# A change to a kernel

A Trainium2 kernel in Tile for eight cores. Each change is traced through the code before it is run; then its result is given, and at the end why.

## The inputs

From the reference program:

~~~python
kernel_name = 'mk_conv_preact_d2_conv_nchw512_8159a9'
_drawn_inputs = setup_float32
def setup_float32(seed: int = 0):
    np.random.seed(seed)
    _w = jnp.asarray
    def _rec_inputs():
        import jax
        import jax.numpy as jnp
        _gk = jax.random.key(0)
        x = -0.0005207 + 1.001 * jax.random.normal(jax.random.fold_in(_gk, 1), (1, 512, 64, 64), jnp.float32)
        return x
    x = _rec_inputs()
    def _L0_conv_setup():
        import jax, jax.numpy as jnp
        import numpy as np
        HEADS = 8
        def _conv1x1(x, w, gain):
            return jnp.einsum('bcxy,oc->boxy', x, w * gain)
        key = jax.random.key(0)
        ks = jax.random.split(key, 5)
        B, C, H, W = (1, 512, 64, 64)
        dim_inner = 512
        fmap = jax.random.normal(ks[0], (B, C, H, W), jnp.float32)
        wq = jax.random.normal(ks[1], (dim_inner, C), jnp.float32)
        wk = jax.random.normal(ks[2], (dim_inner, C), jnp.float32)
        wv = jax.random.normal(ks[3], (dim_inner, C), jnp.float32)
        wo = jax.random.normal(ks[4], (C, dim_inner), jnp.float32)
        return {'fmap': fmap, 'wq': wq, 'wk': wk, 'wv': wv, 'wo': wo}
    _L0_conv_all = _L0_conv_setup()
    _L0_conv_in = {k: v for k, v in _L0_conv_all.items() if k in ('wq', 'wk', 'wv', 'wo', )}
    del _L0_conv_all
    def _L1_conv_setup():
        import jax, jax.numpy as jnp
        import numpy as np
        SCOPE = 63
        IN_CHANNELS = 512
        DAMP = 0.12
        STD = 8.0
        def _mexican_hat(scope, damping, std):
            x = jnp.arange(scope, dtype=jnp.float32) - (scope - 1) / 2.0
            norm = damping * (2.0 / (jnp.sqrt(3.0 * std) * np.pi ** 0.25))
            k = norm * (1.0 - (x / std) ** 2) * jnp.exp(-x ** 2 / (2.0 * std ** 2))
            return k[None, None, :]
        def _pad_roll(k, in_channels, scope):
            pad_left = (in_channels - scope) // 2
            pad_right = in_channels - scope - pad_left
            padded = jnp.concatenate([jnp.zeros((pad_left,), k.dtype), k, jnp.zeros((pad_right,), k.dtype)])
            return jnp.roll(padded, in_channels // 2 + 1)
        key = jax.random.key(0)
        activations = jax.random.normal(key, (32, IN_CHANNELS, 56, 56), dtype=jnp.float32)
        inhibition_filter = _mexican_hat(SCOPE, DAMP, STD)
        return {'activations': activations, 'inhibition_filter': inhibition_filter}
    _L1_conv_all = _L1_conv_setup()
    _L1_conv_in = {k: v for k, v in _L1_conv_all.items() if k in ('inhibition_filter', )}
    del _L1_conv_all
    return {
        "x": x,
        "L0_conv_wq": _L0_conv_in["wq"],
        "L0_conv_wk": _L0_conv_in["wk"],
        "L0_conv_wv": _L0_conv_in["wv"],
        "L0_conv_wo": _L0_conv_in["wo"],
        "L1_conv_inhibition_filter": _L1_conv_in["inhibition_filter"],
    }
def setup_float32(seed=0):
    import zlib
    import numpy as np
    out = dict(_drawn_inputs(seed))
    spreads = {}
    factors = {}
    for name, (base, spread) in spreads.items():
        noise = np.random.default_rng([zlib.crc32(name.encode()), seed]).standard_normal(out[name].shape)
        drawn = base * np.exp(spread * noise) if base else spread * noise
        out[name] = jnp.asarray(drawn.astype(out[name].dtype))
    for name, factor in factors.items():
        out[name] = (out[name] * factor).astype(out[name].dtype)
    return out
def setup_inputs():
    return {k: jnp.asarray(v).astype(jnp.bfloat16) for k, v in setup_float32(0).items()}
~~~

## The kernel

This version passes the check below. Parts that the changes do not touch are left out, as marked.

~~~python
import numpy as np
import ml_dtypes
from concourse import mybir, bass
from concourse.kernels.custom_comms.operand import get_peer_info
from concourse.libnrt import ArmIdentity
BF = mybir.dt.bfloat16
F32 = mybir.dt.float32
ALL = [list(range(8))]
AF = mybir.ActivationFunctionType
ALU = mybir.AluOpType
AX = mybir.AxisListType
ET = mybir.EngineType
GAIN = 1.0 / float(np.sqrt(512.0))
EPS = 1e-5
NT = 8
SAFE = 200.0
CORE = ("core_a", "core_b", "hbm")
def input_shard_spec():
    return {
        "L0_conv_wq": (CORE, None),
        "L0_conv_wk": (CORE, None),
        "L0_conv_wv": (CORE, None),
    }
_PA = {}
def _logical_to_pa(l):
    if not _PA:
        for k in range(128):
            a = ArmIdentity(k, n=128)
            _PA[a.logical] = a.pa
    return _PA[l]
def _consts():
    p = np.arange(128)
    g1 = (p[:, None] // 32 == np.arange(4)[None, :]) / 32.0
# ... lines 34 to 43 left out
def kernel(tc, ins, outs):
    nc = tc.nc
    x = ins["x"].rearrange("b c h w -> (b c) (h w)")
    of = outs[0].rearrange("b c h w -> (b c) (h w)")
    wq, wk, wv, wo = (ins["L0_conv_" + n] for n in ("wq", "wk", "wv", "wo"))
# ... lines 49 to 52 left out
    with (
        tc.sbuf_pool(name="sb", bufs=1) as sb,
        tc.sbuf_pool(name="pp", bufs=28) as pp,
        tc.sbuf_pool(name="wk", bufs=2) as wkp,
        tc.tile_pool(name="dr", bufs=1, space=bass.MemoryType.DRAM) as dr,
# ... lines 58 to 60 left out
    ):
        ct = sb.tile([128, 276], F32, name="ct")
        G1, K8, Q32 = ct[:, 0:4], ct[0:32, 4:12], ct[0:32, 12:140]
        GM2, SEL2 = ct[:, 140:148], ct[0:8, 148:276]
        sel8 = sb.tile([8, 1024], BF, name="sel8")
        ident = sb.tile([128, 128], BF, name="ident")
        wqk_sb = sb.tile([128, 512], BF, name="wqk_sb")
        wv_sb = sb.tile([64, 512], BF, name="wv_sb")
        wo_sb = sb.tile([128, 4, 512], BF, name="wo_sb")
        woT = sb.tile([64, 8, 512], BF, name="woT")
        xs = sb.tile([128, 2048], BF, name="xs")
        xbig = sb.tile([128, NT * 2048], BF, name="xbig")
        xt = [xbig[:, t * 2048:(t + 1) * 2048].rearrange("p (k f) -> p k f", k=4) for t in range(NT)]
        big = [xbig[:, m * 4096:(m + 1) * 4096].rearrange("p (r f) -> p r f", r=8) for m in range(4)]
        xres = sb.tile([128, 4, 512], BF, name="xres")
        wT = sb.tile([128, 4, 192], BF, name="wT")
        wS = sb.tile([128, 4, 192], BF, name="wS")
        bv = sb.tile([64, 1], F32, name="bv")
        epsg = sb.tile([128, 1], F32, name="epsg")
        nbqk = sb.tile([128, 1], F32, name="nbqk")
        fr2 = sb.tile([128, 512], BF, name="fr2")
        gate = dr.tile([1, 2], F32, name="gate")
        qTa = sb.tile([128, NT * 512], BF, name="qTa")
        qT = [qTa[:, t * 512:(t + 1) * 512] for t in range(NT)]
        slowT = sb.tile([64, NT * 512], BF, name="slowT")
        um = sb.tile([128, 256], mybir.dt.uint8, name="um")
        zero = sb.tile([128, 256], BF, name="zero")
        oh8 = sb.tile([64, 8, 8], F32, name="oh8")
        mx = sb.tile([128, NT, 8], F32, name="mx")
        flag = sb.tile([1, 1], mybir.dt.int32, name="flag")
        Vr = sb.tile([128, 32, 64], BF, name="Vr")
        AAr = sb.tile([8, 512], F32, name="AAr")
        AAh = [sb.tile([8, 2, 2, 128], BF, name=f"AAh{i}") for i in range(3)]
        kTa = sb.tile([128, NT, 256], BF, name="kTa")
        kT = [kTa[:, t, :].rearrange("p (g j) -> p g j", g=2) for t in range(NT)]
        Vpa = sb.tile([128, NT * 4, 65], BF, name="Vpa")
        Vp = [Vpa[:, t * 4:(t + 1) * 4, :] for t in range(NT)]
        oTa = sb.tile([64, NT * 512], BF, name="oTa")
        oT = [oTa[:, t * 512:(t + 1) * 512] for t in range(NT)]
        rx = [sb.tile([64, 8, 64], BF, name=f"rx{t}") for t in range(NT)]
        x2 = sb.tile([128, 4, 512], F32, name="x2")
        x2b = xs[:].rearrange("p (k f) -> p k f", k=4)
        Ts = sb.tile([128, 4, 384], BF, name="Ts")
        own = wo_sb
        ones2 = sb.tile([128, 2], BF, name="ones2")
        fr = sb.tile([128, 512], BF, name="fr")
        Tt = sb.tile([128, 384], BF, name="Tt")
        scr = dr.tile([128, 512], BF, name="scr")
        gst = sb.tile([32, 2], F32, name="gst")
        gmine = sb.tile([4, 2], F32, name="gmine")
        gst2 = sb.tile([8, 8, 8], F32, name="gst2")
        gmine2 = sb.tile([8, 8], F32, name="gmine2")
        s12 = sb.tile([128, NT, 4, 2], F32, name="s12")
        s12p = sb.tile([128, 4, 2], F32, name="s12p")
        epst = sb.tile([128, 1], F32, name="epst")
        with tc.collective(replica_groups=ALL, shared_outs=[gst[:], gst2[:]] + [r[:] for r in rx] + [xbig[:]],
# ... lines 117 to 120 left out
            with tc.manual_schedule(engines={ET.PE, ET.Activation, ET.DVE, ET.SP, ET.Pool}):
# ... lines 122 to 142 left out
                def load_chunk(t, ks=range(4)):
                    for k in ks:
                        nc.sync.dma_start(out=xt[t][:, k, :].rearrange("p (c u) -> p c u", c=8), in_=xk[t, :, k])
                load_chunk(0, (0, 1, 2))
                warm = ps_s.tile([128, 2, 512], F32, name="warm", tag="S")
                def warm_pe(n, wide=512):
                    for _ in range(n):
                        nc.tensor.matmul(warm[:, 0, 0:wide], fr[:, 0:128], fr[:, 0:wide], start=True, stop=True)
                warm_pe(8)
                pw = ps_m.tile([128, 4, 128], BF, name="pw", tag="misc")
                pv = ps_m.tile([128, 4, 64], BF, name="pv", tag="misc")
# ... lines 154 to 156 left out
                st1 = wkp.tile([128, 4, 6], F32, name="st1")
                mv1 = wkp.tile([128, 2], F32, name="mv1")
# ... lines 159 to 162 left out
                pg = ps_m.tile([128, 512], F32, name="pg", tag="misc")
# ... lines 164 to 189 left out
                def var_of(ms, tag):
                    var = wkp.tile([128, 4], F32, name="var" + tag)
                    m2 = wkp.tile([128, 4], F32, name="m2" + tag)
                    nc.vector.tensor_tensor(m2[:], ms[:, :, 0], ms[:, :, 0], ALU.mult)
                    nc.vector.tensor_tensor(var[:], ms[:, :, 1], m2[:], ALU.subtract)
                    nc.vector.tensor_scalar_max(var[:], var[:], 0.0)
                    return var, m2
                gk = wkp.tile([32, 4, 2], F32, name="gk")
                nc.vector.tensor_tensor(gk[:], K8.rearrange("g (k s) -> g k s", s=2),
                                        gst[:].unsqueeze(1).broadcast_to([32, 4, 2]), ALU.mult)
                pg2 = ps_m.tile([128, 512], F32, name="pg2", tag="misc")
                nc.tensor.matmul(pg2[:, 0:8], Q32, gk[:].rearrange("g k s -> g (k s)"), start=True, stop=True)
                warm_pe(5)
                ms1 = sb.tile([128, 4, 2], F32, name="ms1")
                nc.vector.tensor_copy(ms1[:].rearrange("p k s -> p (k s)"), pg2[:, 0:8])
                var1, lv1 = var_of(ms1, "1")
                r1 = sb.tile([128, 4], F32, name="r1")
                nc.scalar.activation(lv1[:], var1[:], AF.Ln, bias=epsg[:], scale=512.0)
                nc.scalar.activation(r1[:], lv1[:], AF.Exp, scale=-0.5)
                mh = sb.tile([128, 4, 2], BF, name="mh")
                nc.vector.tensor_copy(mh[:, :, 0], ms1[:, :, 0])
                nc.vector.tensor_tensor(mh[:, :, 1], ms1[:, :, 0], mh[:, :, 0], ALU.subtract)
                pq0 = [ps_m.tile([128, 512], F32, name=f"pq0{h}", tag="misc") for h in range(2)]
                pb = ps_s.tile([128, 2, 512], F32, name="pb", tag="S")[:, 0, :]
# ... lines 214 to 219 left out
                for k in range(4):
                    nc.tensor.matmul(pb[0:64, 4:6], wS[:, k, 128:192], mh[:, k, :], start=False, stop=(k == 3),
                                     skip_group_check=True)
                nc.vector.tensor_reduce(nbqk[:], pb[:, 0:2], AX.X, ALU.add, negate=True)
                def qkv_pieces(t):
                    box = {}
                    def qk_mm():
                        if t < 2:
                            ph_ = pq0
                            if t == 1:
                                ph_ = [ps_m.tile([128, 512], F32, name=f"pq1{h}", tag="misc") for h in range(2)]
                                for h in range(2):
                                    for k in range(4):
                                        nc.tensor.matmul(ph_[h][:, 0:256], wS[:, k, 0:128],
                                                         xt[1][:, k, h * 256:(h + 1) * 256], start=(k == 0), stop=(k == 3))
                            q0 = qT[t][0:64, :].rearrange("d (h j) -> d h j", h=2)
                            q1 = qT[t][64:128, :].rearrange("d (h j) -> d h j", h=2)
                            nq, nk = nbqk[0:64, :], nbqk[64:128, :]
                            pa_, pb_ = ph_
                            nc.vector.tensor_scalar(q0[:, 0], pa_[0:64, 0:256], nq, None, ALU.add)
                            nc.scalar.activation(q0[:, 1], pb_[0:64, 0:256], AF.Identity, bias=nq)
                            nc.vector.tensor_scalar(kT[t][0:64, 0], pa_[64:128, 0:128], nk, None, ALU.add)
                            nc.scalar.activation(kT[t][0:64, 1], pb_[64:128, 0:128], AF.Identity, bias=nk)
                            nc.vector.tensor_scalar(kT[t][64:128, 0], pa_[64:128, 128:256], nk, None, ALU.add)
                            nc.scalar.activation(kT[t][64:128, 1], pb_[64:128, 128:256], AF.Identity, bias=nk)
                            nc.vector.tensor_copy(q1[:, 0], q0[:, 0])
                            nc.vector.tensor_copy(q1[:, 1], q0[:, 1])
                            if t == 0:
                                nc.vector.tensor_reduce(bv[:], pb[0:64, 4:6], AX.X, ALU.add)
                                warm_pe(5)
                        else:
                            p = ps_m.tile([128, 512], F32, name="pqk", tag="misc")
                            for k in range(4):
                                nc.tensor.matmul(p[:], wS[:, k, 0:128], xt[t][:, k, :], start=(k == 0), stop=(k == 3))
                            pk = p[64:128, :].rearrange("p (a b j) -> p a b j", b=2, j=128)
                            nc.vector.tensor_scalar(qT[t][0:64, :], p[0:64, :], nbqk[0:64, :], None, ALU.add)
                            nc.vector.tensor_scalar(kT[t][0:64], pk[:, :, 0, :], nbqk[64:128, :], None, ALU.add)
                            nc.vector.tensor_scalar(kT[t][64:128], pk[:, :, 1, :], nbqk[64:128, :], None, ALU.add)
                            nc.vector.tensor_copy(qT[t][64:128, :], qT[t][0:64, :])
                        box["qs"] = wkp.tile([64, 512], BF, name="qsq", bufs=3)
                        nc.vector.tensor_tensor(box["qs"][:], qT[t][0:64, :], qT[t][0:64, :], ALU.mult)
                        box["ks"] = wkp.tile([128, 2, 128], BF, name="ksq", bufs=3)
                        nc.gpsimd.tensor_tensor(box["ks"][:], kT[t], kT[t], ALU.mult)
                    def v_mm():
                        v = ps_m.tile([128, 512], F32, name="pvv", tag="misc")
                        for jb in range(4):
                            for k in range(4):
                                nc.tensor.matmul(v[:, jb * 64:(jb + 1) * 64], xt[t][:, k, jb * 128:(jb + 1) * 128],
                                                 wS[:, k, 128:192], start=(jb == 0 and k == 0), stop=(k == 3),
                                                 skip_group_check=True)
                        nc.vector.tensor_copy(Vr[:, 4 * t:4 * t + 4, :], v[:, 0:256].rearrange("p (j d) -> p j d", d=64))
                    def aa_mm():
                        v = ps_m.tile([128, 8], F32, name="paa8", tag="misc")
                        for jb in range(4):
                            nc.tensor.matmul(v[:, jb:jb + 1], box["qs"][:, jb * 128:(jb + 1) * 128],
                                             ones2[0:64, 0:1], start=(jb == 0), stop=True, skip_group_check=True)
                        for g in range(2):
                            nc.tensor.matmul(v[:, 4 + 2 * g:6 + 2 * g], box["ks"][:, g, :], ones2[:],
                                             start=False, stop=True, skip_group_check=True)
                        w = wkp.tile([128, 4], F32, name="wj", bufs=3)
                        nc.scalar.activation(w[:], v[:, 0:4], AF.Exp, scale=-0.125)
                        nc.vector.tensor_copy(mx[:, t, :], v[:])
                        nc.gpsimd.tensor_tensor(Vp[t][:, :, 0:64], Vr[:, 4 * t:4 * t + 4, :],
                                                w[:].unsqueeze(2).broadcast_to([128, 4, 64]), ALU.mult)
                        nc.gpsimd.tensor_copy(Vp[t][:, :, 64], w[:])
                    return [(1050, qk_mm), (550, v_mm), (220, aa_mm)]
                P = {}
                acc = {}
                def QK(b, t, g):
                    s = ps_s.tile([128, 2, 512], F32, name="S", tag="S")
                    for h in range(2):
                        r = slice(64 * h, 64 * h + 64)
                        nc.tensor.matmul(s[:, h, :], kT[t][r, g, :], qT[b][r, :], start=True, stop=True)
                    pt = pp.tile([128, 2, 512], BF, name="P", tag="P")
                    nc.scalar.activation(pt[:], s[:], AF.Exp, scale=0.25)
                    P[(b, t, g)] = pt
                def AV(b, t, g):
                    if b not in acc:
                        acc[b] = [ps_a.tile([128, 512], F32, name=f"acc{h}", tag=f"acc{h}") for h in range(2)]
                    pt = P.pop((b, t, g))
                    first = (t == 0 and g == 0)
                    last = (t == NT - 1 and g == 1)
                    for e in range(2):
                        jb = 2 * g + e
                        for i in range(4):
                            if b == NT - 1:
                                nc.tensor.matmul(acc[b][0][:, i * 65:(i + 1) * 65], pt[:, e, i * 128:(i + 1) * 128],
                                                 Vp[t][:, jb, :], start=(first and e == 0 and i == 0),
                                                 stop=(last and e == 1), skip_group_check=True)
                                continue
                            for h in range(2):
                                r = slice(64 * h, 64 * h + 64)
                                nc.tensor.matmul(acc[b][h][:, i * 65:(i + 1) * 65], pt[r, e, i * 128:(i + 1) * 128],
                                                 Vp[t][r, jb, :], start=(first and e == 0 and i == 0),
                                                 stop=(last and e == 1), skip_group_check=True)
                def finish(b):
                    a0, a1 = acc.pop(b)
                    if b == NT - 1:
                        so = a0[:, 0:260].rearrange("p (i d) -> p i d", d=65)
                    else:
                        so = wkp.tile([128, 4, 65], F32, name="so")[:]
                        sof = so.rearrange("p i d -> p (i d)")
                        nc.vector.tensor_copy(sof, a0[:, 0:260])
                        nc.vector.tensor_tensor(sof, sof, a1[:, 0:260], ALU.add)
                    rc = wkp.tile([128, 4], F32, name="rc")
                    nc.vector.reciprocal(rc[:], so[:, :, 64])
                    on = wkp.tile([128, 4, 64], BF, name="on")
                    nc.vector.tensor_tensor(on[:], so[:, :, 0:64], rc[:].unsqueeze(2).broadcast_to([128, 4, 64]), ALU.mult)
                    if b < 3:
                        nc.vector.copy_predicated(on[:].rearrange("p i d -> p (i d)"), um[:], zero[:])
                    def tr():
                        p = ps_m.tile([64, 512], BF, name="ptr", tag="misc")
                        for i in range(4):
                            nc.tensor.transpose(p[:, i * 128:(i + 1) * 128], on[:, i, :], ident[:])
                        nc.vector.scalar_tensor_tensor(oT[b], p[:], bv[:], slowT[:, b * 512:(b + 1) * 512],
                                                       ALU.subtract, ALU.add)
                        cc.remote_dma_broadcast_einops(rx[b][:], oT[b], remote_sem=s_a2a[b],
                                                       rearrange="R d (S u) -> S d R u")
                        cc.wait_inc(s_a2a[b], 16, acquire=[rx[b][:]])
                    return tr
                def proj_pieces(b):
                    box = {}
                    def part(m):
                        if m == 0:
                            box["p"] = ps_m.tile([128, 4, 64], F32, name="py", tag="misc")
                        for h in range(8):
                            nc.tensor.matmul(box["p"][:, m, :], woT[:, h, m * 128:(m + 1) * 128], rx[b][:, h, :],
                                             start=(m == 0 and h == 0), stop=(h == 7), skip_group_check=True)
                        if m == 3:
                            proj_end(b, box["p"])
                    return [lambda m=m: part(m) for m in range(4)]
                def proj_end(b, p):
                    sl = slice(b * 64, b * 64 + 64)
                    for m in range(4):
                        nc.vector.scalar_tensor_tensor(x2[:, m, sl], p[:, m, :], GAIN, xres[:, m, sl], ALU.mult, ALU.add,
                                                       accum_out=s12[:, b, m, 0:1])
                        jk = wkp.tile([128, 64], F32, name="junk", tag=f"junk{m}")
# ... lines 357 to 365 left out
                def wo_piece(m):
                    def f():
                        p = ps_m.tile([64, 8, 128], BF, name="pwo", tag="misc")
                        for h in range(8):
                            nc.tensor.transpose(p[:, h, :], wo_sb[:, m, h * 64:(h + 1) * 64], ident[:])
                        nc.vector.tensor_copy(woT[:, :, m * 128:(m + 1) * 128], p[:])
                    return (600, f, None)
                def range_flag():
                    mr = wkp.tile([128, 1], BF, name="mr")
                    nc.vector.tensor_reduce(mr[:], mx[:].rearrange("p t c -> p (t c)"), AX.X, ALU.max)
                    p = ps_m.tile([128, 512], F32, name="pfl", tag="misc")
                    nc.tensor.matmul(p[0:1, 0:128], mr[:], ident[:], start=True, stop=True)
                    m1 = wkp.tile([1, 1], F32, name="m1")
                    nc.vector.tensor_reduce(m1[:], p[0:1, 0:128], AX.X, ALU.max)
                    nc.vector.tensor_scalar(flag[:], m1[:], SAFE, None, ALU.is_le)
                def true_max_path():
                    safe = nc.values_load(flag[0:1, 0:1], engines=[ET.PE, ET.Activation, ET.DVE, ET.Pool, ET.SP], min_val=0, max_val=1)
                    with tc.If(safe == 0, preferred_fallthrough_block=True):
                        paa = ps_m.tile([8, 512], F32, name="paa", tag="misc")
                        for t in range(NT):
                            sq = wkp.tile([64, 512], F32, name="sqf")
# ... lines 387 to 394 left out
                        for e in range(2):
                            nc.vector.tensor_copy(oTa[:, e * 2048:(e + 1) * 2048],
                                                  kTa[64 * e:64 * e + 64].rearrange("p t j -> p (t j)"))
                        def logits(s, i, t):
                            for e in range(2):
                                nc.tensor.matmul(s[:, e, 0:256], qTa[0:64, bass.ds(i * 128, 128)],
                                                 oTa[:, bass.ds(t * 256 + e * 2048, 256)],
                                                 start=True, stop=False)
                                for n_, a in enumerate(AAh):
                                    nc.tensor.matmul(s[:, e, 0:256].rearrange("p (g j) -> p g j", g=2),
                                                     sel8[:, bass.ds(t * 128, 128)], a[:, :, e, :],
                                                     start=False, stop=(n_ == 2))
                        mc = wkp.tile([128, NT], F32, name="mc")
                        nm = wkp.tile([128, 1], F32, name="nm")
                        sums = wkp.tile([128, NT], F32, name="sums")
                        rs = wkp.tile([128, 1], F32, name="rs")
                        os_ = wkp.tile([128, 64], BF, name="os")
                        pt = wkp.tile([128, 2, 256], BF, name="pts")
                        pj = wkp.tile([128, 4, 128], BF, name="pjs")
                        with tc.For_i(0, 32, 1) as i:
                            with tc.For_i(0, NT, 1) as t:
                                s = ps_s.tile([128, 2, 512], F32, name="Ss", tag="S")
# ... lines 417 to 420 left out
                            ac = ps_m.tile([128, 64], F32, name="acs", tag="misc")
                            nc.tensor.matmul(ac[:], zero[:, 0:128], zero[:, 0:64], start=True, stop=False, skip_group_check=True)
                            with tc.For_i(0, NT, 1) as t:
                                s = ps_s.tile([128, 2, 512], F32, name="Ss", tag="S")
# ... lines 425 to 427 left out
                                pq = ps_m.tile([128, 4, 128], BF, name="pqs", tag="misc")
# ... lines 429 to 438 left out
                            po = ps_m.tile([64, 128], BF, name="pos", tag="misc")
# ... lines 440 to 452 left out
                fill = []
                for t in range(NT):
                    fill += [(c, f, (t, i)) for i, (c, f) in enumerate(qkv_pieces(t))]
                fill += [wo_piece(m) for m in range(4)]
                delayed = []
                guarded = []
                hold = [0]
                ran = set()
                step_of = {}
                popped_at = {}
                def fill_ready(n):
                    if not fill:
                        return False
                    key = fill[0][2]
                    if key is None:
                        return True
                    if key[1] == 2 and popped_at.get((key[0], 0), n) > n - 2:
                        return False
                    return key[0] <= steps_t(n) + 2
                def steps_t(n):
                    return max(steps[min(n, len(steps) - 1)][:2])
                def pop_fill(n):
                    c, f, key = fill.pop(0)
                    popped_at[key] = n
                    f()
                    ran.add(key)
                    return c
                def run_av(n):
                    b, t, g = avq.pop(0)
                    AV(b, t, g)
                    if t == NT - 1 and g == 1:
                        tr = finish(b)
                        delayed.append((n + 2, 300, tr))
                        for i_, f_ in enumerate(proj_pieces(b)):
                            delayed.append((n + 9 + i_, 320, f_))
                        hold[0] = n + 1
                pop_fill(-2)
                bud = 0
                guard_at = None
                for n, (b, t, g) in enumerate(steps):
                    while (max(b, t), 0) not in ran:
                        bud -= pop_fill(n)
                    if guard_at is None and (NT - 1, 2) in ran:
                        range_flag()
                        guard_at = n + 4
                    if guard_at == n:
                        true_max_path()
                        guarded.append(n)
                    QK(b, t, g)
                    step_of[(b, t, g)] = n
                    bud = min(bud + 620, 1400)
                    while bud > 0:
                        if delayed and delayed[0][0] <= n:
                            _, c, f = delayed.pop(0)
                            f()
                            bud -= c
                        elif fill_ready(n) and not (fill[0][2] is None and avq and step_of.get(avq[0], n) <= n - 12):
                            bud -= pop_fill(n)
                        elif avq and n >= hold[0] and step_of.get(avq[0], 10 ** 9) <= n - 2 and (avq[0][1], 2) in ran and (
                                guarded or avq[0] != (0, NT - 1, 1)):
                            run_av(n)
                            bud -= 300
                        else:
                            break
                n = len(steps)
                while avq:
                    run_av(n)
                wt2 = ps_s.tile([128, 2, 512], F32, name="wt2", tag="S")
                def warm2(n):
                    for _ in range(n):
                        nc.tensor.matmul(wt2[:, 0, :], fr[:, 0:128], fr[:], start=True, stop=True)
                for i, (_, _, f) in enumerate(delayed):
                    warm2(3 if i == 0 else 6 if i == 1 else 0)
                    f()
                warm2(2)
                ph = ps_m.tile([128, 512], F32, name="ph", tag="misc")
# ... lines 529 to 534 left out
                ph2 = ps_m.tile([128, 512], F32, name="ph2", tag="misc")
                nc.tensor.matmul(ph2[:, 0:64], SEL2, gst2[:].rearrange("g r f -> g (r f)"), start=True, stop=True)
                warm2(6)
                ms2 = sb.tile([128, 4, 2], F32, name="ms2")
# ... lines 539 to 541 left out
                r2 = sb.tile([128, 4], F32, name="r2")
                nc.scalar.activation(lv2[:], var2[:], AF.Ln, bias=epst[:])
                nc.scalar.activation(r2[:], lv2[:], AF.Exp, scale=-0.5)
                mb2 = sb.tile([128, 4], BF, name="mb2")
# ... lines 546 to 548 left out
                pbt = [ps_s.tile([128, 2, 512], F32, name=f"pbias{h}", tag="S") for h in range(2)]
                for m in range(4):
                    pc = ps_m.tile([128, 512], F32, name="pc", tag="misc")
# ... lines 552 to 559 left out
                for arm in tc.SwitchCoreId([ET.Pool, ET.SP], n=128):
# ... lines 561 to 567 left out
                    else:
                        cnt = 0
                        cc.wait_entry_barrier(synchronizes=[big[0]])
                        for q in range(1, 8):
                            info = get_peer_info(_logical_to_pa(arm.logical + q), arm.pa)
                            cnt += bin(info.peer_dma_mask).count("1")
                        def put_own(m):
                            nc.sync.dma_start(out=of[m * 128:(m + 1) * 128, 0:512], in_=own[:, m, :])
                        def put_big(m):
                            cc.wait_inc(s_out[m], cnt, acquire=[big[m]])
                            nc.sync.dma_start(out=of[m * 128:(m + 1) * 128, 512:4096],
                                              in_=big[m][:, 1:8, :].rearrange("p r f -> p (r f)"))
# ... lines 580 to 588 left out
~~~

## The check

Each version is built for the chip and then run in the instruction-level simulator with its race detector on. The run must end, and the outputs must be finite and agree with the reference within bounds. A version can fail by a data race, a semaphore race, a deadlock, NaN or inf, wrong values, a read of memory that it has not written, or a refusal by the build. The simulator fills memory that was never written with NaN and refuses most reads of bytes that still belong to an earlier tile. Tile gives a tile its slot at its first write; tiles of one tag take their slots in the order in which the code first writes them, while other ready work may be reordered; a deadlock over slots is found when the kernel is built.

## Change 1, to the kernel above

~~~diff
--- before.py
+++ after.py
@@ -52,7 +52,7 @@
     ident_d = nc.inline_tensor(np.eye(128).astype(ml_dtypes.bfloat16), name="constb")
     with (
         tc.sbuf_pool(name="sb", bufs=1) as sb,
-        tc.sbuf_pool(name="pp", bufs=28) as pp,
+        tc.sbuf_pool(name="pp", bufs=29) as pp,
         tc.sbuf_pool(name="wk", bufs=2) as wkp,
         tc.tile_pool(name="dr", bufs=1, space=bass.MemoryType.DRAM) as dr,
         tc.psum_pool(name="ps", bufs=2) as ps_s,
@@ -199,7 +199,7 @@
                                         gst[:].unsqueeze(1).broadcast_to([32, 4, 2]), ALU.mult)
                 pg2 = ps_m.tile([128, 512], F32, name="pg2", tag="misc")
                 nc.tensor.matmul(pg2[:, 0:8], Q32, gk[:].rearrange("g k s -> g (k s)"), start=True, stop=True)
-                warm_pe(5)
+                warm_pe(3)
                 ms1 = sb.tile([128, 4, 2], F32, name="ms1")
                 nc.vector.tensor_copy(ms1[:].rearrange("p k s -> p (k s)"), pg2[:, 0:8])
                 var1, lv1 = var_of(ms1, "1")
@@ -210,7 +210,8 @@
                 nc.vector.tensor_copy(mh[:, :, 0], ms1[:, :, 0])
                 nc.vector.tensor_tensor(mh[:, :, 1], ms1[:, :, 0], mh[:, :, 0], ALU.subtract)
                 pq0 = [ps_m.tile([128, 512], F32, name=f"pq0{h}", tag="misc") for h in range(2)]
-                pb = ps_s.tile([128, 2, 512], F32, name="pb", tag="S")[:, 0, :]
+                pbs = ps_s.tile([128, 2, 512], F32, name="pb", tag="S")
+                pb, pbv = pbs[:, 0, :], pbs[:, 1, :]
                 for k in range(4):
                     nc.vector.tensor_scalar(wS[:, k, :], wT[:, k, :], r1[:, k:k + 1], None, ALU.mult)
                     nc.tensor.matmul(pb[:, 0:2], wS[:, k, 0:128], mh[:, k, :], start=(k == 0), stop=(k == 3))
@@ -218,71 +219,71 @@
                         nc.tensor.matmul(pq0[h][:, 0:256], wS[:, k, 0:128], xt[0][:, k, h * 256:(h + 1) * 256],
                                          start=(k == 0), stop=(k == 3))
                 for k in range(4):
-                    nc.tensor.matmul(pb[0:64, 4:6], wS[:, k, 128:192], mh[:, k, :], start=False, stop=(k == 3),
-                                     skip_group_check=True)
+                    nc.tensor.matmul(pbv[0:64, 4:6], wS[:, k, 128:192], mh[:, k, :], start=(k == 0), stop=(k == 3))
                 nc.vector.tensor_reduce(nbqk[:], pb[:, 0:2], AX.X, ALU.add, negate=True)
                 def qkv_pieces(t):
                     box = {}
-                    def qk_mm():
-                        if t < 2:
-                            ph_ = pq0
-                            if t == 1:
-                                ph_ = [ps_m.tile([128, 512], F32, name=f"pq1{h}", tag="misc") for h in range(2)]
-                                for h in range(2):
-                                    for k in range(4):
-                                        nc.tensor.matmul(ph_[h][:, 0:256], wS[:, k, 0:128],
-                                                         xt[1][:, k, h * 256:(h + 1) * 256], start=(k == 0), stop=(k == 3))
+                    def qk_mm(half=1):
+                        if t == 0:
                             q0 = qT[t][0:64, :].rearrange("d (h j) -> d h j", h=2)
                             q1 = qT[t][64:128, :].rearrange("d (h j) -> d h j", h=2)
                             nq, nk = nbqk[0:64, :], nbqk[64:128, :]
-                            pa_, pb_ = ph_
+                            pa_, pb_ = pq0
                             nc.vector.tensor_scalar(q0[:, 0], pa_[0:64, 0:256], nq, None, ALU.add)
                             nc.scalar.activation(q0[:, 1], pb_[0:64, 0:256], AF.Identity, bias=nq)
                             nc.vector.tensor_scalar(kT[t][0:64, 0], pa_[64:128, 0:128], nk, None, ALU.add)
+                            nc.scalar.activation(q1[:, 1], pb_[0:64, 0:256], AF.Identity, bias=nq)
+                            nc.vector.tensor_copy(q1[:, 0], q0[:, 0])
+                            nc.vector.tensor_scalar(kT[t][64:128, 0], pa_[64:128, 128:256], nk, None, ALU.add)
                             nc.scalar.activation(kT[t][0:64, 1], pb_[64:128, 0:128], AF.Identity, bias=nk)
-                            nc.vector.tensor_scalar(kT[t][64:128, 0], pa_[64:128, 128:256], nk, None, ALU.add)
                             nc.scalar.activation(kT[t][64:128, 1], pb_[64:128, 128:256], AF.Identity, bias=nk)
-                            nc.vector.tensor_copy(q1[:, 0], q0[:, 0])
-                            nc.vector.tensor_copy(q1[:, 1], q0[:, 1])
-                            if t == 0:
-                                nc.vector.tensor_reduce(bv[:], pb[0:64, 4:6], AX.X, ALU.add)
-                                warm_pe(5)
+                            nc.vector.tensor_reduce(bv[:], pbv[0:64, 4:6], AX.X, ALU.add)
+                            warm_pe(4)
                         else:
-                            p = ps_m.tile([128, 512], F32, name="pqk", tag="misc")
-                            for k in range(4):
+                            if half == 0:
+                                box["p"] = ps_m.tile([128, 512], F32, name="pqk", tag="misc")
+                            p = box["p"]
+                            for k in (2 * half, 2 * half + 1):
                                 nc.tensor.matmul(p[:], wS[:, k, 0:128], xt[t][:, k, :], start=(k == 0), stop=(k == 3))
+                            if half == 0:
+                                return
                             pk = p[64:128, :].rearrange("p (a b j) -> p a b j", b=2, j=128)
                             nc.vector.tensor_scalar(qT[t][0:64, :], p[0:64, :], nbqk[0:64, :], None, ALU.add)
                             nc.vector.tensor_scalar(kT[t][0:64], pk[:, :, 0, :], nbqk[64:128, :], None, ALU.add)
+                            nc.vector.tensor_copy(qT[t][64:128, :], qT[t][0:64, :])
                             nc.vector.tensor_scalar(kT[t][64:128], pk[:, :, 1, :], nbqk[64:128, :], None, ALU.add)
-                            nc.vector.tensor_copy(qT[t][64:128, :], qT[t][0:64, :])
                         box["qs"] = wkp.tile([64, 512], BF, name="qsq", bufs=3)
                         nc.vector.tensor_tensor(box["qs"][:], qT[t][0:64, :], qT[t][0:64, :], ALU.mult)
                         box["ks"] = wkp.tile([128, 2, 128], BF, name="ksq", bufs=3)
                         nc.gpsimd.tensor_tensor(box["ks"][:], kT[t], kT[t], ALU.mult)
-                    def v_mm():
-                        v = ps_m.tile([128, 512], F32, name="pvv", tag="misc")
-                        for jb in range(4):
+                    def v_mm(half):
+                        if half == 0:
+                            box["v"] = ps_m.tile([128, 512], F32, name="pvv", tag="misc")
+                        v = box["v"]
+                        for jb in (2 * half, 2 * half + 1):
                             for k in range(4):
                                 nc.tensor.matmul(v[:, jb * 64:(jb + 1) * 64], xt[t][:, k, jb * 128:(jb + 1) * 128],
                                                  wS[:, k, 128:192], start=(jb == 0 and k == 0), stop=(k == 3),
                                                  skip_group_check=True)
-                        nc.vector.tensor_copy(Vr[:, 4 * t:4 * t + 4, :], v[:, 0:256].rearrange("p (j d) -> p j d", d=64))
+                        if half == 1:
+                            nc.vector.tensor_copy(Vr[:, 4 * t:4 * t + 4, :], v[:, 0:256].rearrange("p (j d) -> p j d", d=64))
                     def aa_mm():
                         v = ps_m.tile([128, 8], F32, name="paa8", tag="misc")
                         for jb in range(4):
                             nc.tensor.matmul(v[:, jb:jb + 1], box["qs"][:, jb * 128:(jb + 1) * 128],
                                              ones2[0:64, 0:1], start=(jb == 0), stop=True, skip_group_check=True)
                         for g in range(2):
-                            nc.tensor.matmul(v[:, 4 + 2 * g:6 + 2 * g], box["ks"][:, g, :], ones2[:],
-                                             start=False, stop=True, skip_group_check=True)
+                            for e in range(2):
+                                r = slice(64 * e, 64 * e + 64)
+                                nc.tensor.matmul(v[:, 4 + 2 * g + e:5 + 2 * g + e], box["ks"][r, g, :], ones2[r, e:e + 1],
+                                                 start=False, stop=True, skip_group_check=True)
                         w = wkp.tile([128, 4], F32, name="wj", bufs=3)
                         nc.scalar.activation(w[:], v[:, 0:4], AF.Exp, scale=-0.125)
                         nc.vector.tensor_copy(mx[:, t, :], v[:])
                         nc.gpsimd.tensor_tensor(Vp[t][:, :, 0:64], Vr[:, 4 * t:4 * t + 4, :],
                                                 w[:].unsqueeze(2).broadcast_to([128, 4, 64]), ALU.mult)
                         nc.gpsimd.tensor_copy(Vp[t][:, :, 64], w[:])
-                    return [(1050, qk_mm), (550, v_mm), (220, aa_mm)]
+                    return qk_mm, v_mm, aa_mm
                 P = {}
                 acc = {}
                 def QK(b, t, g):
@@ -369,10 +370,11 @@
                         for h in range(8):
                             nc.tensor.transpose(p[:, h, :], wo_sb[:, m, h * 64:(h + 1) * 64], ident[:])
                         nc.vector.tensor_copy(woT[:, :, m * 128:(m + 1) * 128], p[:])
-                    return (600, f, None)
+                    return f
+                mr = sb.tile([128, 1], BF, name="mr")
+                def range_max():
+                    nc.vector.tensor_reduce(mr[:], mx[:].rearrange("p t c -> p (t c)"), AX.X, ALU.max)
                 def range_flag():
-                    mr = wkp.tile([128, 1], BF, name="mr")
-                    nc.vector.tensor_reduce(mr[:], mx[:].rearrange("p t c -> p (t c)"), AX.X, ALU.max)
                     p = ps_m.tile([128, 512], F32, name="pfl", tag="misc")
                     nc.tensor.matmul(p[0:1, 0:128], mr[:], ident[:], start=True, stop=True)
                     m1 = wkp.tile([1, 1], F32, name="m1")
@@ -450,79 +452,159 @@
                     seq += [(b, t) for t in range(NT)]
                 steps = [(b, t, g) for b, t in seq for g in range(2)]
                 avq = [(b, t, g) for b in range(NT) for t in range(NT) for g in range(2)]
-                fill = []
-                for t in range(NT):
-                    fill += [(c, f, (t, i)) for i, (c, f) in enumerate(qkv_pieces(t))]
-                fill += [wo_piece(m) for m in range(4)]
-                delayed = []
-                guarded = []
-                hold = [0]
-                ran = set()
-                step_of = {}
-                popped_at = {}
-                def fill_ready(n):
-                    if not fill:
-                        return False
-                    key = fill[0][2]
-                    if key is None:
-                        return True
-                    if key[1] == 2 and popped_at.get((key[0], 0), n) > n - 2:
-                        return False
-                    return key[0] <= steps_t(n) + 2
-                def steps_t(n):
-                    return max(steps[min(n, len(steps) - 1)][:2])
-                def pop_fill(n):
-                    c, f, key = fill.pop(0)
-                    popped_at[key] = n
-                    f()
-                    ran.add(key)
-                    return c
-                def run_av(n):
-                    b, t, g = avq.pop(0)
-                    AV(b, t, g)
-                    if t == NT - 1 and g == 1:
-                        tr = finish(b)
-                        delayed.append((n + 2, 300, tr))
+                SEM, QKC, SW, EXPC = 0.19, 0.265, 0.11, 0.905
+                need = {}
+                for n, (b, t, g) in enumerate(steps):
+                    for c in (b, t):
+                        need.setdefault(c, n)
+                fns = [qkv_pieces(t) for t in range(NT)]
+                st = dict(pe=21.3, mode=128, dve=21.3, misc=[0.0, 0.0], acc=0.0)
+                qk_done, v_done, v_ready, exp_end, step_of = {}, {}, {}, {}, {}
+                xr = [20.0 + 2.92 * c for c in range(NT)]
+                todo = {(k, t) for t in range(NT) for k in ("qA", "qB", "vA", "vB", "aa")} - {("qA", 0)}
+                todo |= {("wo", m) for m in range(4)}
+                later = []
+                guard = dict(stage=0, n=0)
+                def spend(cost, mode, start=0.0):
+                    st["pe"] = max(st["pe"], start) + (SW if mode != st["mode"] else 0.0) + cost
+                    st["mode"] = mode
+                def dve(dur):
+                    st["dve"] = max(st["dve"], st["pe"] + SEM) + dur
+                    return st["dve"]
+                def slot():
+                    return st["misc"].pop(0)
+                def cands(n):
+                    out = []
+                    for c, (rd, cost, mode, sl, f) in enumerate(later[:1]):
+                        out.append((-1, rd, cost, mode, sl, ("late", c)))
+                    for t in range(NT):
+                        if ("qA", t) in todo:
+                            out.append((3 * t, xr[t], 0.53, 128, True, ("qA", t)))
+                        elif ("qB", t) in todo:
+                            out.append((3 * t, xr[t], 0.53, 128, False, ("qB", t)))
+                        if ("vA", t) in todo:
+                            out.append((3 * t + 1.5, xr[t], 0.27, 128, True, ("vA", t)))
+                        elif ("vB", t) in todo:
+                            out.append((3 * t - 0.5, xr[t], 0.27, 128, False, ("vB", t)))
+                        elif ("aa", t) in todo and t in qk_done:
+                            out.append((3 * t + 1, max(qk_done[t] + 1.1, v_done[t]), 0.15, 64, True, ("aa", t)))
+                    for m in range(4):
+                        if ("wo", m) in todo:
+                            out.append((30 + m, 46.0, 0.55, 128, True, ("wo", m)))
+                            break
+                    if avq:
+                        a = avq[0]
+                        if a in step_of and a[1] in v_ready and (guard["stage"] == 3 or a != (0, NT - 1, 1)):
+                            rd = max(exp_end[step_of[a]] + 0.1, v_ready[a[1]], st["acc"] if a[1:] == (0, 0) else 0)
+                            lag = n - step_of[a]
+                            out.append((-2 if lag > 24 else 10 if lag > 16 else 28, rd, 0.29, 128 if a[0] == NT - 1 else 64,
+                                        False, ("av", a)))
+                    return sorted(out, key=lambda o: o[0])
+                def run(o, n):
+                    _, rd, cost, mode, sl, (kind, a) = o
+                    start = max(rd, slot()) if sl else rd
+                    spend(cost, mode, start)
+                    todo.discard((kind, a))
+                    if kind == "late":
+                        later.pop(0)[4]()
+                    elif kind == "qA":
+                        fns[a][0](0)
+                    elif kind == "qB":
+                        fns[a][0](1)
+                        qk_done[a] = dve(1.66)
+                        if a:
+                            st["misc"].append(qk_done[a])
+                        dve(0.34)
+                    elif kind == "vA":
+                        fns[a][1](0)
+                    elif kind == "vB":
+                        fns[a][1](1)
+                        v_done[a] = dve(0.33) + 0.1
+                        st["misc"].append(st["dve"])
+                    elif kind == "aa":
+                        fns[a][2]()
+                        exp_end[n] += 0.06
+                        v_ready[a] = max(exp_end[n], st["pe"] + SEM) + 1.0
+                        st["misc"].append(max(exp_end[n], dve(0.07)) + 0.1)
+                    elif kind == "wo":
+                        wo_piece(a)()
+                        st["misc"].append(dve(0.6))
+                    elif kind == "av":
+                        avq.pop(0)
+                        AV(*a)
+                        if a[1] == NT - 1 and a[2] == 1:
+                            finish_block(a[0])
+                def finish_block(b):
+                    tr = finish(b)
+                    st["acc"] = dve(1.0)
+                    t_on = dve(0.9 if b < 3 else 0.55) + 0.1
+                    def do_tr():
+                        tr()
+                        st["misc"].append(dve(0.67))
+                        t_rx = st["dve"] + 1.8
                         for i_, f_ in enumerate(proj_pieces(b)):
-                            delayed.append((n + 9 + i_, 320, f_))
-                        hold[0] = n + 1
-                pop_fill(-2)
-                bud = 0
-                guard_at = None
+                            later.append((t_rx, 0.28, 64, i_ == 0, lambda i_=i_, f_=f_: do_proj(i_, f_)))
+                    def do_proj(i_, f_):
+                        f_()
+                        if i_ == 3:
+                            st["misc"].append(dve(0.6))
+                            dve(0.6)
+                    later.append((t_on, 0.28, 128, True, do_tr))
+                run((0, 0, 0.0, 128, False, ("qB", 0)), -1)
+                qk_done[0] = 22.4
                 for n, (b, t, g) in enumerate(steps):
-                    while (max(b, t), 0) not in ran:
-                        bud -= pop_fill(n)
-                    if guard_at is None and (NT - 1, 2) in ran:
+                    for c in (b, t):
+                        for kind in ("qA", "qB"):
+                            if (kind, c) in todo:
+                                run([o for o in cands(n) if o[5] == (kind, c)][0], n)
+                    if guard["stage"] == 0 and not any(k == "aa" for k, _ in todo):
+                        range_max()
+                        dve(0.14)
+                        guard.update(stage=1, n=n)
+                    elif guard["stage"] == 1 and n >= guard["n"] + 2:
+                        slot()
                         range_flag()
-                        guard_at = n + 4
-                    if guard_at == n:
+                        spend(0.1, 128)
+                        st["misc"].append(dve(0.3))
+                        guard.update(stage=2, n=n)
+                    elif guard["stage"] == 2 and n >= guard["n"] + 4:
                         true_max_path()
-                        guarded.append(n)
+                        guard.update(stage=3, n=n)
                     QK(b, t, g)
                     step_of[(b, t, g)] = n
-                    bud = min(bud + 620, 1400)
-                    while bud > 0:
-                        if delayed and delayed[0][0] <= n:
-                            _, c, f = delayed.pop(0)
-                            f()
-                            bud -= c
-                        elif fill_ready(n) and not (fill[0][2] is None and avq and step_of.get(avq[0], n) <= n - 12):
-                            bud -= pop_fill(n)
-                        elif avq and n >= hold[0] and step_of.get(avq[0], 10 ** 9) <= n - 2 and (avq[0][1], 2) in ran and (
-                                guarded or avq[0] != (0, NT - 1, 1)):
-                            run_av(n)
-                            bud -= 300
-                        else:
+                    spend(QKC, 64, max(exp_end.get(n - 2, 0) + 0.07, qk_done[b] + 0.1, qk_done[t] + 0.1))
+                    exp_end[n] = max(exp_end.get(n - 1, 0), st["pe"] + SEM) + EXPC
+                    while True:
+                        lim = exp_end[n] - SEM - QKC
+                        pick = None
+                        for o in cands(n):
+                            pr, rd, cost, mode, sl, (kind, a) = o
+                            start = max(st["pe"], rd, st["misc"][0] if sl and st["misc"] else 0.0)
+                            if sl and not st["misc"]:
+                                continue
+                            end = start + cost + (SW if mode != st["mode"] else 0) + (SW if mode != 64 else 0)
+                            urgent = kind in ("qA", "qB") and n >= need[a] - 5 and start <= exp_end[n] - 0.3
+                            if pr == -2 or end <= lim or (urgent and st["pe"] < lim - 0.1):
+                                pick = o
+                                break
+                        if pick is None:
                             break
+                        run(pick, n)
                 n = len(steps)
                 while avq:
-                    run_av(n)
+                    run([o for o in cands(n) if o[5][0] == "av"][0], n)
+                delayed = []
+                while later:
+                    delayed.append(later.pop(0)[4])
+                assert not todo, todo
                 wt2 = ps_s.tile([128, 2, 512], F32, name="wt2", tag="S")
                 def warm2(n):
                     for _ in range(n):
                         nc.tensor.matmul(wt2[:, 0, :], fr[:, 0:128], fr[:], start=True, stop=True)
-                for i, (_, _, f) in enumerate(delayed):
-                    warm2(3 if i == 0 else 6 if i == 1 else 0)
+                warm2(3)
+                delayed[0]()
+                warm2(6)
+                for _, _, _, _, f in later:
                     f()
                 warm2(2)
                 ph = ps_m.tile([128, 512], F32, name="ph", tag="misc")
~~~

### Trace

1. Hunks in order.
 - `pp` goes from 28 to 29 buffers (tag P, 2048 B per partition each).
 - `warm_pe(5)` becomes 3.
 - `pb` is split into `pb` (bank 0 of an S tile) and `pbv` (bank 1); the v-bias matmuls target `pbv`.
 - `qk_mm` and `v_mm` take halves, so a misc tile stays open between calls. Chunk 1 joins the general path, and `q1[:, 1]` is written by ACT from PSUM.
 - `aa_mm` splits each `ks` matmul into two of 64 rows, all into `v`, one misc bank.
 - `mr` moves to `sb`; `range_max` is split from `range_flag`.
 - The step scheduler becomes a Python timing model over `todo`, `later` and `misc`.
 - The tail runs `delayed[0]` and then `later`.

2. Space. Adding the visible tiles gives about 127.9 kB in `sb`, 29 * 2048 = 59,392 B in `pp`, and about 19 to 20 kB in `wk`. That is near 207 kB against about 208 KiB (212,992 B) usable. Some tiles are left out, so no exact total can be formed. The growth in `pp` is 2048 B, and the visible sum still fits.

3. `pb` and `pbv`. The tile `pbs` is [128, 2, 512] F32, so `pbs[:, 0, :]` and `pbs[:, 1, :]` are separate 2 KiB banks. Does `pbv` start clean? Its matmuls use `start=(k == 0)`, which clears bits in bank 1 only, so bank 0 keeps its sums. Before, the v bias used `start=False` in the shared bank. The read `nc.vector.tensor_reduce(bv[:], pbv[0:64, 4:6], ...)` uses the new name and the written columns. This closes.

4. Chunk 0. `nc.scalar.activation(q1[:, 1], pb_[0:64, 0:256], AF.Identity, bias=nq)` has input and bias on partitions 0 to 63 and output on 64 to 127. The neighbouring ACT write `kT[t][0:64, 1]` from `pb_[64:128]` shifts by the same amount the other way. `q1[:, 0]` is copied from `q0[:, 0]`, which DVE has already written. Every quarter of `qT[0]` and `kT[0]` is written. The initial call is `fns[0][0](1)`, which enters the `t == 0` branch and needs no `box["p"]`. It closes.

5. Halves for t >= 1. `qA` makes `box["p"]` and runs k = 0, 1, with start on k = 0. `qB` runs k = 2, 3, with stop on k = 3, then the DVE reads. `v_mm(0)` starts at jb = 0, k = 0, and jb = 2, 3 fall on bits cleared by that start. No other group is opened in that bank meanwhile, because the open tile keeps its slot.
 Can both misc slots be open when a forced `qA` needs one? A slot can be held by one q group and one v group. `qB` of an earlier chunk has priority 3t with the same cost and no slot, so it precedes the next `qA`. `late` items need block 0 finished, which needs `guard["stage"] == 3`, hence every `aa` done. In the voluntary loop `if sl and not st["misc"]: continue` skips items that need a slot. No failure follows from the printed lines; the sequence itself is partly left out.

6. P slots. The hold on `(0, NT - 1, 1)` lasts until stage 3, at least 6 steps after `range_max`, against 4 before. Forced AVs begin at a lag above 24. The outstanding count depends on `seq`, whose first lines are left out, so a slot deadlock can be neither shown nor excluded. The pool did grow by one.

7. `aa_mm`. The new lines are `r = slice(64 * e, 64 * e + 64)` and `nc.tensor.matmul(v[:, 4 + 2 * g + e:5 + 2 * g + e], box["ks"][r, g, :], ones2[r, e:e + 1], start=False, ...)`. Trips:
 - g = 0, e = 0: rows 0 to 63 into column 4.
 - g = 0, e = 1: rows 64 to 127 into column 5.
 - g = 1, e = 0: rows 0 to 63 into column 6.
 - g = 1, e = 1: rows 64 to 127 into column 7.
 Values: column 4 + 2g + e gets the sum over half e, matching the old result if `ones2` selects halves. `start=False` overwrites, since jb = 0 cleared the bank's bits. The arithmetic closes.

8. Are those neighbours ordered in PSUM? Operands starting at partition 0 and at partition 64 with 64 rows are different row tiles of the array. The Trainium skill's tensor engine page says matmuls on different row groups run concurrently, starting about 4 ns apart. Its PSUM page says different row tiles may not access one PSUM bank at the same time and that software must keep them apart. It reports the collision error from 4 fp32 columns per matmul and silently wrong sums at 1 or 2.
 Here `v` is `ps_m.tile([128, 8], F32)`, a single bank, and all four matmuls write all 128 partitions of it. Disjoint columns do not help, since the hazard is by bank and quadrant.

9. Does anything separate them? No instruction stands between e = 0 and e = 1, both are on the PE queue, and no wait is written. Tile gives two TensorE instructions queue order only, which is not enough across row tiles.
 Contrast the other row-tiled pairs. `QK` writes `s[:, h, :]`, a bank per h. `AV` writes `acc[b][h]`, a bank per h. For b = 7 a single bank is used, but with the full 128 rows in `pt[:, e, ...]`. The old `ks` matmul also used all 128 rows, after `qs` matmuls on rows 0 to 63 alone. So only the new lines put two row tiles into one bank, and they do so eight times.

10. Tail. `later` is emptied into `delayed`, and only `delayed[0]()` runs. Could a block 6 piece be dropped? Per step about 0.905 - 0.265 = 0.64 is free, room for two AVs of 0.29, so the backlog should shrink well before the end. Block 6 then finishes early in block 7's 16 steps, and its four pieces need only about 2 us plus slots. `later` should then hold just `do_tr` of block 7, which appends four five-element tuples that `for _, _, _, _, f in later` unpacks. This probably closes, though it cannot be proved without the whole sequence.

11. `mr` in `sb` is written by `range_max` at stage 1 and read by `range_flag` at least two steps later. All `aa` have left `todo` by then, so `mx` is fully written. This closes.

12. Ranking. The row-tile bank conflict in `aa_mm` occurs for every t on every schedule and does not depend on an unseen line. The P-slot and dropped-piece questions are only possible faults. The forecast is a PSUM bank conflict between the e = 0 and e = 1 `ks` matmuls of the first `aa_mm`.

Verdict before the run: it fails with a data race (chance of passing: 27 in 100).

### Result

The version failed with a data race.

~~~text
concourse.bass_interp.WorkerRaceCondition: Worker process crashed during simulation: 1 (exit code 1), 2 (exit code 1), 3 (exit code 1), 4 (exit code 1), 5 (exit code 1), 6 (exit code 1), 7 (exit code 1), 8 (exit code 1)
Worker 1 raised bass_rust.PsumBankConflict: PSUM bank conflict (core 0): PE WRITE(paa8_389) and the earlier PE WRITE(paa8_389) both use PSUM bank 6, partitions 0-31, and nothing orders them: the earlier instruction is PE instruction #148 and engine PE is only synchronized with PE instructions through #134. PSUM collision: two Tensor Engine matmuls from different row tiles (stationary operands at SBUF partitions 0 and 64, tiling mode 64x128) write the same PSUM bank quadrant (partitions 0-127 and 0-127) without ordering. The PE array runs different row tiles of one tiling mode concurrently; on  [cut]
Prior Instruction I-394 :  PE Matmult out=[dt.float32@paa8_389_set+4:[[8, 128], [1, 1]]] in=[dt.bfloat16@ones2_156_set:[[2, 64], [1, 1]], dt.bfloat16@ksq_341_set:[[256, 64], [1, 128]]] start_tensor_calc=False stop_tensor_calc=True tile_size=(64, 128) tile_position=(0, 0) ldweights=False  layer=timed_kernel
Current Instruction I-395 :  PE Matmult out=[dt.float32@paa8_389_set+5:[[8, 128], [1, 1]]] in=[dt.bfloat16@ones2_156_set+129:[[2, 64], [1, 1]], dt.bfloat16@ksq_341_set+16384:[[256, 64], [1, 128]]] start_tensor_calc=False stop_tensor_calc=True tile_size=(64, 128) tile_position=(64, 0) ldweights=False  layer=timed_kernel
Prior Instruction Traceback:
File "kernel.py", line 592, in kernel
run(pick, n)
File "kernel.py", line 525, in run
fns[a][2]()
File "kernel.py", line 278, in aa_mm
nc.tensor.matmul(v[:, 4 + 2 * g + e:5 + 2 * g + e], box["ks"][r, g, :], ones2[r, e:e + 1],
~~~

## Trying a fix

Steps 8 and 9 found it: instructions I-394 and I-395 are the `e = 0` and `e = 1` writes to `paa8_389` at `+4` and `+5`, tile positions (0, 0) and (64, 0), in bank 6. One full-row matmul per `g` removes the pair.

~~~diff
--- before.py
+++ after.py
@@ -274,8 +274,6 @@
                                              ones2[0:64, 0:1], start=(jb == 0), stop=True, skip_group_check=True)
                         for g in range(2):
-                            for e in range(2):
-                                r = slice(64 * e, 64 * e + 64)
-                                nc.tensor.matmul(v[:, 4 + 2 * g + e:5 + 2 * g + e], box["ks"][r, g, :], ones2[r, e:e + 1],
-                                                 start=False, stop=True, skip_group_check=True)
+                            nc.tensor.matmul(v[:, 4 + 2 * g:6 + 2 * g], box["ks"][:, g, :], ones2[:],
+                                             start=False, stop=True, skip_group_check=True)
                         w = wkp.tile([128, 4], F32, name="wj", bufs=3)
                         nc.scalar.activation(w[:], v[:, 0:4], AF.Exp, scale=-0.125)
~~~

No matmul into `v` then starts at partition 64, and the form is the one that passed before the change. Bank and buffer counts stay as they are. The remaining risk lies in what the early stop hid: the new step order, and the tail, which runs only `delayed[0]` and would lose any item behind it. Both look unlikely, since AV work should catch up well before the end. Chance of passing: 85 in 100.

The patched version passed the check.

The pass confirms that no ordering fault remains in the key sums and that the new step order and tail hold in the simulator; the patched version was not run on a chip. The patch cures the fault and gives up only the split into 64-row halves, while the Python model still counts `aa` as mode 64. Writing the `e = 1` sums to a second bank would also keep the row tiles apart, but it needs another PSUM tile with a `start=True` of its own, and whether a slot is free for it was not tried.

## Why change 1 failed

The deciding rule is in the Trainium skill's PSUM page: two row tiles may not write one bank quadrant at the same time, and software must order them. Before the change each key sum used all 128 rows, so no matmul into `v` began at partition 64. The page reports silently wrong sums at 1 to 2 columns per matmul on trn2, so on a chip the sums could come out wrong.

The trace in hindsight. Steps 7 to 9 decided it: two row tiles, one bank, nothing between them.

The eight of step 9 counts calls of `aa_mm`, one per chunk t; each call holds two e = 0/e = 1 pairs (g = 0 and 1), so there are sixteen such pairs.

Steps 5, 6 and 10 rested on the left-out start of `seq` or on estimates. The failing run reached simulation, so the build had found no slot deadlock and the schedule's Python had run to its end. The patch leaves the Python model's inputs alone, so the patched version calls the pieces in the same order; its pass shows that step 10's tail drops no piece that the outputs need.

To carry over. When matmuls take their contraction rows from different row tiles, as after a split of 128 rows into 64-row halves, check whether they write the same quadrant of one PSUM bank with nothing but queue order between them; separate columns do not protect them.
